# A change to a kernel

A Trainium2 kernel in raw Bass. Each change is traced through the code before it is run; then its result is given, and at the end why.

## The inputs

From the reference program:

~~~python
kernel_name = 'mk_audio_tower_d1_tok_audfeat512_r4_9bf9b0'
~~~

The reference program's inputs, by name, type and shape:

~~~text
x: float32 [32, 256, 64]
L0_tok_kernel: float32 [9, 64, 128]
L0_tok_bias: float32 [128]
L0_attn_in_proj_w: float32 [128, 644]
L0_attn_conv_w: float32 [384, 1, 4]
L0_attn_conv_b: float32 [384]
L0_attn_dt_bias: float32 [4]
L0_attn_A_log: float32 [4]
L0_attn_D_skip: float32 [4]
L0_attn_norm_w: float32 [256]
L0_attn_out_proj_w: float32 [256, 128]
L0_ffn_ln_in_g: float32 [128]
L0_ffn_ln_in_b: float32 [128]
L0_ffn_router_w: float32 [128, 16]
L0_ffn_router_b: float32 [16]
L0_ffn_ew1: float32 [16, 128, 512]
L0_ffn_eb1: float32 [16, 512]
L0_ffn_ew2: float32 [16, 512, 128]
L0_ffn_eb2: float32 [16, 128]
L0_ffn_sw1: float32 [128, 256]
L0_ffn_sb1: float32 [256]
L0_ffn_sw2: float32 [256, 128]
L0_ffn_sb2: float32 [128]
L0_ffn_ff_ln_g: float32 [128]
L0_ffn_ff_ln_b: float32 [128]
L0_ffn_ff_w1: float32 [128, 512]
L0_ffn_ff_b1: float32 [512]
L0_ffn_ff_w2: float32 [512, 128]
L0_ffn_ff_b2: float32 [128]
~~~

## The kernel

This version passes the check below. Parts that the changes do not touch are left out, as marked.

~~~python
import concourse.bass as bass
from concourse import mybir
from collections import namedtuple
from contextlib import ExitStack
Unit = namedtuple("Unit", "u n q")
def skewed(eng, body, units, turns=2):
    def unit(i, c):
        return Unit(turns * i + c, i + c // turns, c % turns)
    body(unit(0, 0), None, None)
    body(unit(0, 1), unit(0, 0), None)
    for c in range(turns):
        body(unit(0, c + 2), unit(0, c + 1), unit(0, c))
# ... lines 13 to 30 left out
def ahead(eng, front, back, units, lead, turns=2):
    def unit(i, c):
        return Unit(turns * i + c, i + c // turns, c % turns)
    def both(i, c):
# ... lines 35 to 48 left out
def later(eng, counter, value):
    if not isinstance(value, int) or value > 0:
        eng.wait_ge(counter, value)
def audio_tower(nc, x2, tok_kernel, tok_bias, in_proj, conv_w, conv_b, dt_bias, A_log, D_skip, norm_w,
# ... lines 53 to 56 left out
    i32 = mybir.dt.int32
# ... lines 58 to 60 left out
    ds = bass.ds
    SEQS, LIN, CIN, TAPS = 32, 256, 64, 9
    L = LIN - TAPS + 1
    F = 128
    CH = L // 2
    UNITS = SEQS // 2
    NCH = 2 * SEQS
    UT = 2 * L
    NH, HD, NS = 4, 64, 64
    DI = NH * HD
    KC = 4
    PADL = KC - 1
    E, DH, DSH = 16, 512, 256
    NF = DH // 128
    TEMP = 0.7
    EPS = 1e-5
    TOK_EPS = 1e-7
    LAM = 1.0 / (1.0 + TOK_EPS)
    T = SEQS * L
    BLK = 128
    NBLK = (2 * T) // BLK + E - 1
    CAP = (T // BLK + 1) * BLK
    SPARE = E + 1
    SLOTS = E * CAP + SPARE * BLK
# ... lines 85 to 88 left out
    GROUPS = [range(u, u + 2) for u in range(0, UNITS - 2, 2)] + [range(u, u + 1) for u in (UNITS - 2, UNITS - 1)]
    ROUTE_AT = [g[-1] + 4 for g in GROUPS[:-1]]
    EW = DH + NF + F
    x_slots = nc.dram_tensor("x_slots", (SLOTS, F + 1), fp32, kind="Internal").ap()
    y_tokens = nc.dram_tensor("y_tokens", (CH * 2 * NCH, F), fp32, kind="Internal").ap()
    ctx = ExitStack()
    with ctx:
        def sb(name, shape, dt=fp32):
            return ctx.enter_context(nc.sbuf_tensor(name, shape, dt))
# ... lines 98 to 123 left out
        b_s2 = sb("b_s2", [CH, F])
# ... lines 125 to 146 left out
        TABLE = sb("TABLE", [1, 6 * 128], i32)
        TAIL = sb("TAIL", [1, E], i32)
        st3 = sb("st3", [CH, 4, 6])
        mv3 = sb("mv3", [CH, 4, 2])
        ve3 = sb("ve3", [CH, 4])
        rs3 = sb("rs3", [CH, 4])
# ... lines 153 to 165 stand in the diff
        def take(parts, *shape):
            n = 1
# ... lines 168 to 171 left out
            assert pos[0] <= ARENA, pos[0]
# ... lines 173 to 224 left out
        ms = take(CH, 4)
# ... lines 226 to 269 left out
        slot_f = take(CH, 16)
# ... lines 271 to 308 left out
        psum = ctx.enter_context(nc.psum_tensor("psum", [128, 8, 512], fp32))
# ... lines 310 to 336 left out
        with nc.Block() as block:
# ... lines 338 to 356 left out
            def _(pool):
                nc.gpsimd.memset(zero_src[:, 0:F], 0.0)
                nc.gpsimd.memset(zero_src[:, F:F + 1].bitcast(i32), NO_ROW).then_inc(zeros_ready, 1)
                nc.gpsimd.memset(minus_half[:, :], -0.5)
# ... lines 361 to 367 stand in the diff
                nc.gpsimd.memset(ident[:, :], 0.0)
# ... lines 369 to 372 left out
                link(pool, pool_step, nc.gpsimd.iota(iota_r, pattern=[[CAP, E]], base=0, channel_multiplier=0))
# ... lines 374 to 407 left out
            def _(act):
# ... lines 409 to 418 left out
                for full, (hi, lo) in splits:
                    nc.scalar.activation(hi, full, ACT.Copy).then_inc(hi_ready, 1)
# ... lines 421 to 471 left out
        names = ("x_in0 x_in1 xT_psum hn_hi_ready xT_ready x_hi_ready convT_psum cT_ready conv_done tanh_done biased h_ready "
                 "stats_ready rstd_ready hn_ready hnT_psum hnT_ready pd_ready dtu_ready ip_ready ip_used "
                 "bc_psum bc_begun bc_used bct_ready nab_ready exp_ready dt_ready dec_ready px_ready xd_ready g_ready pb_ready scan_done "
                 "m_ready y_psum t_ready yg_ready sq_ready sq_summed po_ready pr_ready ms_ready rr_ready "
                 "po_used dve_link pool_link "
                 "spare_filled st_zeroed ve8_ready rs8_ready xst_ready hhT_psum hhT_ready lg_psum "
                 "lg_ready up_psum up_used ffn_scaled down_psum moe_ready staged mask_ready ranks_psum "
                 "slots_ready idx_ready seen_ready total_psum tail_ready entry_ready entry_psum "
                 "diff_ready gate_ready wload tails_filled")
        s = {n: sem("a_" + n) for n in names.split()}
        S = namedtuple("S", s)(**s)
# ... lines 483 to 489 stand in the diff
            return ROUTE_AT.index(t) if t in ROUTE_AT else None
        def chosen(t):
# ... lines 492 to 497 stand in the diff
            return slice(4 * F * u, 4 * F * (u + 1))
        with nc.Block() as block:
            x2t = x2.rearrange("(n p) c -> p n c", p=128)
            @block.sync
            def _(sp):
# ... lines 503 to 507 left out
                for dst, src in ((lng[:, :], ln_g), (lnb[:, :], ln_b), (rw[:, :], router_w),
                                 (rb[:, :], rows(router_b, CH)), (w_s1[:, :], sw1), (b_s1[:, :], sb1),
                                 (w_s2[:, :, :], sw2.rearrange("(c p) f -> p c f", p=128)),
                                 (b_s2[:, :], rows(sb2, CH)), (fg[:, :], ffg),
# ... lines 512 to 517 left out
                for n in range(SPARE):
                    sp.dma_start(x_slots[E * CAP + n * BLK:E * CAP + (n + 1) * BLK, :], zero_src[:, :])\
                        .then_inc(S.spare_filled, 16)
                for u in range(2, UNITS):
# ... lines 522 to 527 left out
                sp.wait_ge(S.ip_ready, 4 * UNITS)
                sp.wait_ge(S.pd_ready, UNITS)
# ... lines 530 to 532 left out
                sp.wait_ge(S.yg_ready, 2 * UNITS - 2)
                first_layers(LATE, E)
# ... lines 535 to 541 stand in the diff
                sp.wait_ge(S.spare_filled, 16 * SPARE)
                sp.wait_ge(S.wload, 16 * 5)
            @block.tensor
            def _(pe):
# ... lines 546 to 579 left out
                def dt_projection(b, t):
                    pe.wait_ge(S.hnT_ready, b + 1)
                    pe.wait_ge(S.tanh_done, b + 1)
                    later(pe, S.moe_ready, t - 3)
                    for j in range(4):
                        t0 = PADL + CH * (j % 2)
                        last = product(psum[0:CH, 1, 128 * j:128 * j + 128],
                                       [v[:, j // 2, t0:t0 + CH] for v in hnT2[b % 2]],
                                       [v[:, 516:644] for v in w_in2], True, True)
                    last.then_inc(S.pd_ready, 1)
                def bc_projection(b):
                    later(pe, S.ip_used, 4 * b)
                    product(psum[:, 3, 0:UT], [v[:, 512:640] for v in w_in2],
                            [v[:, :, PADL:] for v in hnT2[b % 2]], True, True).then_inc(S.bc_psum, 1)
                def projection(b, k, d):
# ... lines 595 to 599 left out
                    if k == 1:
                        pe.wait_ge(S.ip_used, 4 * b + 1)
                    if k == 2:
                        pe.wait_ge(S.bc_used, b + 1)
                    if k == 3:
                        pe.wait_ge(S.ip_used, 4 * b + 3)
                        if d is not None:
                            pe.wait_ge(S.up_used, 2 * d + 2)
# ... lines 608 to 611 left out
                    else:
                        for w in range(KC):
                            last = product(o, [v[:, w, part * 128:(part + 1) * 128] for v in w_tap2],
                                           [v[:, :, w:w + L] for v in hnT2[b % 2]], w == 0, w == KC - 1)
                    last.then_inc(S.ip_ready, 1)
                def x_rows(b):
                    pe.wait_ge(S.ip_used, 4 * b + 2)
                    later(pe, S.scan_done, 2 * b)
                    for j in range(4):
                        for k in range(2):
                            col = j * DI + k * 128
                            last = nc.tensor.transpose(psum[0:CH, 5 + col // 512,
                                                            col % 512:col % 512 + 128],
                                                       XT[b % 2][:, k, j * CH:(j + 1) * CH], ident[:, :])
# ... lines 626 to 632 stand in the diff
                    pe.wait_ge(S.bct_ready, c + 1)
                    t0 = n * L
                    nc.tensor.matmul(psum[0:CH, 4, 0:L], BT[c % 2][:, t0:t0 + CH], CT[c % 2][:, t0:t0 + L],
                                     start=True, stop=True)
                    nc.tensor.matmul(psum[0:CH, 4, L:L + CH], BT[c % 2][:, t0 + CH:t0 + L],
                                     CT[c % 2][:, t0 + CH:t0 + L], start=True, stop=True)\
                        .then_inc(S.g_ready, 1)
                def decays(c, n):
# ... lines 641 to 646 left out
                    for h in range(NH):
                        for k in range(2):
                            col = (h % 2) * L + k * CH
                            last = nc.tensor.transpose(psum[0:CH, 5 + h // 2, col:col + CH],
                                                       dec[c % 2][:, 2 * n + k, h:h + 1].to_broadcast([CH, CH]),
                                                       ident[0:CH, 0:CH])
                    last.then_inc(S.pb_ready, 1)
# ... lines 654 to 666 stand in the diff
                                                M1[:, h, :], start=False, stop=True)
# ... lines 668 to 673 stand in the diff
                                                    Yg[:, k, j * CH:(j + 1) * CH], w_out[:, k, :],
                                                    start=(k == 0), stop=(k == 1))
# ... lines 676 to 684 stand in the diff
                def hh_transposes(d, a, t):
                    pe.wait_ge(S.xst_ready, d + 1)
                    if a is not None:
                        pe.wait_ge(S.xT_ready, a + 1)
                    else:
                        pe.wait_ge(S.hnT_ready, UNITS)
# ... lines 691 to 696 left out
                def logits(d):
                    if d == 0:
                        pe.wait_ge(ld_ffn, 16 * 15)
                    pe.wait_ge(S.hhT_ready, d + 1)
                    for j in range(4):
                        last = nc.tensor.matmul(psum[0:CH, 0, j * E:(j + 1) * E],
                                                hhT[:, j * CH:(j + 1) * CH], rw[:, :], start=True, stop=True)
                    last.then_inc(S.lg_psum, 1)
                def shared_up(d, b):
                    if b is not None:
# ... lines 707 to 712 stand in the diff
                def shared_down(d, a, b):
                    if d == 0:
                        pe.wait_ge(S.ffn_scaled, 1)
                    pe.wait_ge(S.up_used, 2 * d + 2)
                    if a is not None:
                        pe.wait_ge(S.tanh_done, a + 1)
                    elif b is not None:
# ... lines 720 to 725 stand in the diff
                                                    SH[:, k, j * CH:(j + 1) * CH], w_s2[:, k, :],
                                                    start=(k == 0), stop=(k == 1))
                    last.then_inc(S.down_psum, 1)
                def ranks(m, d):
# ... lines 730 to 733 left out
                    later(pe, S.lg_ready, GROUPS[m][-1] + 1)
                    if m == len(GROUPS) - 1:
                        pe.wait_ge(S.slots_ready, m)
                    n = 4 * len(GROUPS[m])
# ... lines 738 to 741 left out
                                         start=False, stop=False)
# ... lines 743 to 749 stand in the diff
                    if b is not None: dt_projection(b, t); bc_projection(b)
                    if a is not None: x_transposes(a)
                    if b is not None: projection(b, 0, d)
                    if a is not None: conv(a, b)
                    if d is not None: hh_transposes(d, a, t)
                    if c is not None: mix(c, 0)
                    if a is not None: conv_rows(a)
                    if c is not None: scores(c, 1); decays(c, 1)
                    if m is not None: ranks(m, d)
# ... lines 759 to 778 stand in the diff
                last.then_inc(S.entry_psum, 1)
            @block.scalar
            def _(act):
                def x_copy(a):
                    act.wait_ge(S.xT_psum, a + 1)
                    later(act, S.convT_psum, a)
                    nc.scalar.activation(xT2[0][:, :, :], psum[:, 0, :].rearrange("p (b t) -> p b t", b=2),
                                         ACT.Copy).then_inc(S.x_hi_ready, 1)
                def convT_copy(a):
                    act.wait_ge(S.convT_psum, a + 1)
                    later(act, S.conv_done, a)
                    nc.scalar.activation(cT, psum[:, 1, 0:UT], ACT.Copy).then_inc(S.cT_ready, 1)
# ... lines 791 to 797 left out
                def relu(a):
                    act.wait_ge(S.biased, a + 1)
                    nc.scalar.activation(Hb[:, rows_of(a)], v_b, ACT.Relu).then_inc(S.h_ready, 1)
# ... lines 801 to 807 left out
                def normed(d):
                    act.wait_ge(S.rs8_ready, d + 1)
                    if d >= NXS:
                        act.wait_ge(scattered[d % NXS], 128 * (d // NXS))
                    for j in range(4):
                        last = nc.scalar.activation(x_st[d % NXS][0:CH, j, 0, 0:F],
                                                    Hb[:, 4 * F * d + j * F:4 * F * d + (j + 1) * F],
                                                    ACT.Identity, scale=rs8[:, 4 + j:5 + j], bias=nm2[:, j:j + 1])
                    last.then_inc(S.xst_ready, 1)
                def hnT_copy(a):
                    act.wait_ge(S.hnT_psum, a + 1)
                    later(act, S.ip_ready, 4 * (a - 1))
                    nc.scalar.activation(hnT2[a % 2][0][:, :, PADL:],
                                         psum[:, 0, 0:UT].rearrange("p (b t) -> p b t", b=2),
                                         ACT.Copy).then_inc(S.hn_hi_ready, 1)
                def silu(b, k):
# ... lines 824 to 828 left out
                    if what == "z":
                        nc.scalar.activation(Z[b % 2][:, part, :], i, ACT.Silu).then_inc(S.ip_used, 1)
                    else:
                        nc.scalar.activation(XT[b % 2][:, part, :], i, ACT.Silu, bias=cb[:, part:part + 1])\
                            .then_inc(S.ip_used, 1)
                def bc_begin(b):
                    act.wait_ge(S.bc_psum, b + 1)
                    later(act, S.bct_ready, b)
                    nc.scalar.activation(bc_sum.rearrange("p b t -> p (b t)"), psum[:, 3, 0:UT], ACT.Identity,
                                         scale=cw_bc[:, KC - 1:KC], bias=cb[:, 2:3]).then_inc(S.bc_begun, 1)
                def bc_silu(b):
                    act.wait_ge(S.bc_used, b + 1)
                    i = bc_sum.rearrange("p b t -> p (b t)")
                    nc.scalar.activation(BT[b % 2], i[0:64, :], ACT.Silu)
                    nc.scalar.activation(CT[b % 2], i[64:128, :], ACT.Silu).then_inc(S.bct_ready, 1)
                def square(c, n):
                    act.wait_ge(S.yg_ready, 2 * c + n + 1)
                    if n == 0:
                        later(act, S.pr_ready, c)
                    nc.scalar.activation(Sq[:, :, n * L:(n + 1) * L], Yg[:, :, n * L:(n + 1) * L],
                                         ACT.Square).then_inc(S.sq_ready, 1)
                def hhT_copy(d):
                    if d == 0:
                        act.wait_ge(ld_ffn, 16 * 15)
                    act.wait_ge(S.hhT_psum, d + 1)
                    nc.scalar.activation(hhT, psum[:, 0, 0:UT], ACT.Identity, scale=lng[:, 0:1],
                                         bias=lnb[:, 0:1]).then_inc(S.hhT_ready, 1)
                def stage(d):
                    act.wait_ge(S.xst_ready, d + 1)
                    if d < NXS:
                        act.wait_ge(S.st_zeroed, d + 1)
                    nc.scalar.activation(x_st[d % NXS][0:CH, :, :, F].bitcast(i32).rearrange("p j k -> p (j k)"),
                                         row_ids[:, 8 * d:8 * d + 8], ACT.Copy)
                    nc.scalar.activation(x_st[d % NXS][0:CH, :, 1, 0:F], x_st[d % NXS][0:CH, :, 0, 0:F],
                                         ACT.Copy).then_inc(S.staged, 1)
                def shared_silu(d):
                    later(act, S.down_psum, d)
                    for k in range(2):
# ... lines 867 to 882 stand in the diff
                    if d is not None: normed(d)
                    if b is not None: silu(b, 0)
                    if d is not None: stage(d)
                    if b is not None: bc_silu(b)
                    if a is not None: convT_copy(a)
                    if d is not None: hhT_copy(d)
                    if a is not None: tanh(a); relu(a)
                    if b is not None: silu(b, 1)
                    if c is not None: square(c, 0)
                    if b is not None: silu(b, 2)
                    if d is not None: shared_silu(d)
# ... lines 894 to 902 stand in the diff
            @block.gpsimd
            def _(pool):
                last_slot = pool.to_reg(SLOTS - 1)
                def add_bias(a):
                    pool.wait_ge(S.tanh_done, a + 1)
                    later(pool, S.h_ready, a)
                    nc.gpsimd.tensor_tensor(v_b.rearrange("p (j f) -> p j f", f=F),
                                            v_t.rearrange("p (j f) -> p j f", f=F),
                                            tokb[:, :].unsqueeze(1).broadcast_to([CH, 4, F]),
                                            ALU.add).then_inc(S.biased, 1)
                def exp_of(b):
                    pool.wait_ge(S.nab_ready, b + 1)
                    nc.gpsimd.tensor_tensor(ee, euler[0:CH, :], nab, ALU.pow).then_inc(S.exp_ready, 1)
# ... lines 916 to 922 left out
                def decay_of(b):
                    pool.wait_ge(S.dt_ready, b + 1)
                    later(pool, S.pb_ready, 2 * (b - 1))
                    link(pool, S.pool_link, nc.gpsimd.tensor_tensor(
                        dA, dt[b % 2], a_neg[:, :, :].rearrange("p j h -> p (j h)"), ALU.mult))
                    link(pool, S.pool_link, nc.gpsimd.tensor_tensor(ee2, euler[0:CH, :], dA, ALU.pow))
                    nc.gpsimd.tensor_tensor(dec[b % 2].rearrange("p j h -> p (j h)"), ee2, keep[:, :],
                                            ALU.mult).then_inc(S.dec_ready, 1)
                def gate(c, n):
                    pool.wait_ge(S.t_ready, 2 * c + n + 1)
                    if n == 0:
                        pool.wait_ge(S.ip_used, 4 * c + 4)
                        later(pool, S.po_ready, c)
                        later(pool, S.sq_ready, 2 * c)
                    nc.gpsimd.tensor_tensor(Yg[:, :, n * L:(n + 1) * L], Tg[:, :, n * L:(n + 1) * L],
                                            Z[c % 2][:, :, n * L:(n + 1) * L], ALU.mult)\
                        .then_inc(S.yg_ready, 1)
                def rr_of(c):
                    pool.wait_ge(S.ms_ready, c + 1)
                    nc.gpsimd.tensor_tensor(rr, ms, minus_half[0:CH, 0:4], ALU.pow).then_inc(S.rr_ready, 1)
                def rs8_of(c):
# ... lines 944 to 953 left out
                def scatter(u, js):
                    g = group_of(u)
                    if js[0] == 0:
                        pool.wait_ge(S.idx_ready, g + 1)
# ... lines 958 to 960 left out
                    for j in js:
                        for k in range(2):
# ... lines 963 to 972 stand in the diff
                    if v is not None and v < UNITS - 5: scatter(v, (2, 3))
                    if a is not None: add_bias(a)
                    if c is not None: gate(c, 0)
# ... lines 976 to 991 stand in the diff
            def _(dve):
# ... lines 993 to 1015 left out
                def dt_first(b):
# ... lines 1017 to 1026 left out
                def dt_rest(b):
# ... lines 1028 to 1039 left out
                def bc_taps(b):
                    dve.wait_ge(S.bc_begun, b + 1)
                    u = psum[:, 3, 0:UT].rearrange("p (b t) -> p b t", b=2)
                    for back in range(1, KC):
                        o = bc_sum[:, :, back:]
                        last = V.scalar_tensor_tensor(o, u[:, :, 0:L - back], cw_bc[:, KC - 1 - back:KC - back], o,
# ... lines 1046 to 1049 left out
                def x_scale(b):
                    dve.wait_ge(S.px_ready, b + 1)
                    dve.wait_ge(S.dt_ready, b + 1)
                    later(dve, S.y_psum, 2 * b)
                    V.tensor_tensor(Xd.rearrange("p j (h d) -> p (j h) d", d=HD),
                                    psum[0:CH, 5:7, :].rearrange("p k (g d) -> p (k g) d", d=HD),
                                    dt[b % 2].unsqueeze(2).broadcast_to([CH, 4 * NH, HD]),
# ... lines 1057 to 1062 stand in the diff
                            psum[0:CH, 5 + g, 0:2 * L], diag2.rearrange("p h t -> p (h t)"),
                            0.0, ALU.mult, ALU.add)
                def short_scans(c, n):
                    for h in range(NH):
                        col = (h % 2) * L + CH
                        last = V.tensor_tensor_scan(L1[:, h, :], psum[0:CH, 5 + h // 2, col:col + CH],
                                                    ident[0:CH, 0:CH], 0.0, ALU.mult, ALU.add)
                    last.then_inc(S.scan_done, 1)
                def decayed_scores(c, n):
                    w = 2 * c + n
                    dve.wait_ge(S.scan_done, w + 1)
                    dve.wait_ge(S.g_ready, w + 1)
                    later(dve, S.y_psum, w)
                    V.tensor_tensor(M0, L0, psum[0:CH, 4, 0:L].unsqueeze(1).broadcast_to([CH, NH, L]),
                                    ALU.mult)
                    V.tensor_tensor(M1, L1, psum[0:CH, 4, L:L + CH].unsqueeze(1)
                                    .broadcast_to([CH, NH, CH]), ALU.mult).then_inc(S.m_ready, 1)
                def skip_add(c, n):
                    w = 2 * c + n
                    dve.wait_ge(S.y_psum, w + 1)
                    if n == 0:
                        later(dve, S.yg_ready, 2 * c)
# ... lines 1085 to 1091 stand in the diff
                    V.tensor_tensor(Sq[:, 0, :], Sq[:, 0, :], Sq[:, 1, :], ALU.add)\
# ... lines 1093 to 1099 stand in the diff
                    dve.wait_ge(S.po_ready, c + 1)
                    for j in range(4):
                        row = Hb[:, 4 * F * c + j * F:4 * F * c + (j + 1) * F]
                        last = V.scalar_tensor_tensor(row, psum[0:CH, 7, j * F:(j + 1) * F],
                                                      rr[:, j:j + 1], row, ALU.mult, ALU.add)
                    last.then_inc(S.po_used, 1)
                def new_stats(c):
                    dve.wait_ge(S.po_used, c + 1)
# ... lines 1108 to 1117 left out
                    V.tensor_scalar(ve8[:, 0:4], var, EPS, None, ALU.add)
                    V.tensor_scalar(ve8[:, 4:8], var, 1.0 + EPS, EPS * EPS, ALU.mult, ALU.add)\
                        .then_inc(S.ve8_ready, 1)
                def logits(d):
                    dve.wait_ge(S.lg_psum, d + 1)
                    V.tensor_tensor(LG[:, 4 * E * d:4 * E * (d + 1)].rearrange("p (j e) -> p j e", e=E),
# ... lines 1124 to 1129 stand in the diff
                    over_e = lambda v: v.unsqueeze(2).broadcast_to([CH, n, E])
                    rev = rev_iota[0:CH, :].unsqueeze(1).broadcast_to([CH, n, E])
                    lg = LG[:, g.start * E:g.stop * E].rearrange("p (g e) -> p g e", e=E)
                    first, second = oh[:, 0:n, 0, :], oh[:, 0:n, 1, :]
                    kk, ll, kx = key[:, 0:n, :], lg2[:, 0:n, :], k1[:, 0:n]
                    if "first" in parts:
                        dve.wait_ge(S.lg_ready, GROUPS[m][-1] + 1)
# ... lines 1137 to 1140 left out
                        own(V.tensor_tensor(first, rev, over_e(kx), ALU.is_equal))
                        own(V.scalar_tensor_tensor(ll, first, -3.0e38, lg, ALU.mult, ALU.add))
                    if "second" in parts:
# ... lines 1144 to 1147 left out
                        own(V.tensor_tensor(second, rev, over_e(kx), ALU.is_equal))
                        V.tensor_tensor(mask[:, 0:n * E].rearrange("p (g e) -> p g e", e=E), first, second,
                                        ALU.add).then_inc(S.mask_ready, 1)
                def slots(m):
                    n = 4 * len(GROUPS[m])
                    dve.wait_ge(S.ranks_psum, m + 1)
                    V.tensor_tensor(slot[:, 0:n, :],
                                    psum[0:CH, 0, 128:128 + n * E].rearrange("p (g e) -> p g e", e=E),
                                    region[0:CH, :].unsqueeze(1).broadcast_to([CH, n, E]), ALU.add)\
# ... lines 1157 to 1162 left out
                    for k in range(2):
                        last = V.tensor_tensor(pick[:, 0:2 * n, :].rearrange("p (g k) e -> p g k e", k=2)[:, :, k, :],
# ... lines 1165 to 1180 stand in the diff
                        V.tensor_scalar(b_s2[:, :], b_s2[:, :], 0.25, None, ALU.mult)
# ... lines 1182 to 1184 left out
                    if c is not None: long_scans(c, 0)
                    if b is not None: dt_first(b)
                    if a is not None: x_rest(a)
                    if c is not None: short_scans(c, 0); decayed_scores(c, 0)
                    if b is not None: bc_taps(b)
                    if b is not None: dt_rest(b)
                    if c is not None: skip_add(c, 0); long_scans(c, 1); short_scans(c, 1); decayed_scores(c, 1)
                    if a is not None: stats(a)
# ... lines 1193 to 1209 stand in the diff
                V.tensor_scalar(rows_over, blocks, -float(BLK), float(CAP), ALU.mult, ALU.add)
                own(V.tensor_tensor_scan(cumP, blocks, blocks, 0.0, ALU.add, ALU.max))
                own(V.tensor_tensor(le, cumP.unsqueeze(1).broadcast_to([128, 2, E]),
                                    block_no[:, :].unsqueeze(2).broadcast_to([128, 2, E]), ALU.is_le))
                own(V.tensor_tensor(led, le, rows_over.unsqueeze(1).broadcast_to([128, 2, E]), ALU.mult))
                own(V.tensor_reduce(ends, le, AX.X, ALU.add))
                own(V.tensor_reduce(moved, led, AX.X, ALU.add))
                V.scalar_tensor_tensor(entry[:, 0:2], block_no[:, :], float(BLK), moved, ALU.mult, ALU.add)
# ... lines 1218 to 1221 left out
                V.tensor_tensor(lgv, lgv, m1[:, :].unsqueeze(2).broadcast_to([CH, NCH, E]), ALU.subtract)
# ... lines 1223 to 1227 left out
                own(V.reciprocal(VAL[:, 0, :], gsum))
# ... lines 1229 to 1238 stand in the diff
                at[0] = done
# ... lines 1240 to 1245 left out
        names = "xT_psum hT_ready w1_ready up_psum eh_ready down_psum yo_ready"
# ... lines 1247 to 1249 left out
        with nc.Block() as block:
            @block.sync
            def _(sp):
                def load(t):
                    row = sp.value_load(TABLE[0:1, ds(t.u + XROW, 1)], min_val=0, max_val=SLOTS - BLK)
                    later(sp, y_stored[t.q], 16 * t.n)
                    sp.dma_start(xb[t.q], x_slots[ds(row, BLK), :]).then_inc(x_here[t.q], 16)
                streamed(sp, load, NBLK, 8)
            @block.tensor
            def _(pe):
                def body(a, b, c):
# ... lines 1261 to 1276 left out
                    if c:
# ... lines 1278 to 1284 left out
                        last.then_inc(X.down_psum, 1)
# ... lines 1286 to 1298 left out
            def _(pool):
                last_row = pool.to_reg(CH * 2 * NCH - 1)
                def scatter(t):
                    pool.wait_ge(X.yo_ready, t.u + 1)
                    pool.sem_inc(pool_turns)
                    nc.gpsimd.indirect_dma_start(
                        out=y_tokens, out_offset=bass.IndirectOffsetOnAxis(ap=xb[t.q][:, F:F + 1].bitcast(i32), axis=0),
                        in_=YO[t.q], in_offset=None, bounds_check=last_row, oob_is_err=False)\
                        .then_inc(y_stored[t.q], 16)
# ... lines 1308 to 1311 left out
            def _(dve):
                def body(t, _, c):
                    if t:
# ... lines 1315 to 1317 left out
                        nc.vector.tensor_copy(w1_blk[t.q % 4], w1[:, ds(at, EW)]).then_inc(X.w1_ready, 1)
# ... lines 1319 to 1322 left out
                    if c:
                        dve.wait_ge(X.down_psum, c.u + 1)
# ... lines 1325 to 1333 left out
        with nc.Block() as block:
            outv = out.rearrange("(g p) f -> p g f", p=CH)
            @block.sync
            def _(sp):
# ... lines 1338 to 1350 left out
                for q in range(2):
                    sp.wait_ge(stored[q], 32 * (UNITS // 2))
# ... lines 1353 to 1373 left out
            def _(dve):
                step_begin, step = stepper(dve, D.dve_own)
                def mixture(a):
# ... lines 1377 to 1397 left out
                    nc.vector.tensor_scalar(ve3[:, :], mv3[:, :, 1], EPS, None, ALU.add).then_inc(D.ve_ready, 1)
# ... lines 1399 to 1405 left out
                def final(c):
                    dve.wait_ge(D.down_psum, c.u + 1)
# ... lines 1408 to 1419 left out
            def _(pe):
                def body(a, b, c):
# ... lines 1422 to 1428 left out
                    if c:
                        pe.wait_ge(D.up_used, 4 * c.u + 4)
# ... lines 1431 to 1436 left out
                        last.then_inc(D.down_psum, 1)
# ... lines 1438 to 1444 left out
            def _(act):
                def body(a, b, c):
                    if b:
# ... lines 1448 to 1454 left out
                        for k in range(NF):
# ... lines 1456 to 1458 left out
                            nc.scalar.activation(FH[:, k, :], psum[:, 1 + k, 0:UT], ACT.Silu,
                                                 bias=b_f1[:, k:k + 1]).then_inc(D.up_used, 1)
# ... lines 1461 to 1493 left out
~~~

## The check

Each version is built for the chip and then run in the instruction-level simulator with its race detector on. The run must end, and the outputs must be finite and agree with the reference within bounds. A version can fail by a data race, a semaphore race, a deadlock, NaN or inf, wrong values, a read of memory that it has not written, or a refusal by the build. The simulator fills memory that was never written with NaN and refuses most reads of bytes that still belong to an earlier tile.

## Change 1, to the kernel above

~~~diff
--- before.py
+++ after.py
@@ -153,13 +153,13 @@
         ve8 = sb("ve8", [CH, 8])
         rs8 = sb("rs8", [CH, 8])
         zero_src = sb("zero_src", [128, F + 1])
-        idx = [sb(f"idx{q}", [128, 16], i32) for q in range(2)]
+        idx = [sb(f"idx{q}", [128, 16], i32) for q in range(3)]
         seen = sb("seen", [CH, E])
         seen16 = sb("seen16", [CH, E], bf16)
         Hb = sb("Hb", [CH, NCH * F])
         MOE = sb("MOE", [CH, UNITS * 512])
         LG = sb("LG", [CH, NCH * E])
-        ARENA = 31536
+        ARENA = 31520
         arena_at = nc.sbuf_base
         arena = sb("arena", [128, ARENA])
         pos = [0]
@@ -361,7 +361,7 @@
                 nc.gpsimd.memset(euler[:, :], EXP1)
                 nc.gpsimd.memset(eps_row[:, :], EPS)
                 nc.gpsimd.memset(ones_col[:, :], 1.0)
-                for q in range(2):
+                for q in range(3):
                     nc.gpsimd.memset(idx[q][:, :], NO_ROW)
                 nc.gpsimd.memset(ones_sq[:, :], 1.0)
                 nc.gpsimd.memset(band, 1.0)
@@ -483,7 +483,7 @@
         x_in = (S.x_in0, S.x_in1)
         scattered = [sem(f"scattered{q}") for q in range(NXS)]
         chunks = (("x", 0, 2), ("x", 1, 2), ("z", 0, 3), ("z", 1, 3))
-        STEPS = UNITS + 6
+        LAST = UNITS - 1
         def at(t, lag):
             return t - lag if 0 <= t - lag < UNITS else None
         def routed(t):
@@ -492,6 +492,8 @@
             return [m for m in range(len(GROUPS) - 1) if t == GROUPS[m][-1] + 3]
         def routed_before(t):
             return len([m for m in ROUTE_AT if m < t])
+        def sums_bank(c):
+            return 1 if c >= LAST - 1 else 4
         def group_of(u):
             return [u in g for g in GROUPS].index(True)
         def rows_of(u):
@@ -535,7 +537,7 @@
                 sp.wait_ge(S.po_used, UNITS)
                 first_layers(0, LATE)
                 sp.wait_ge(S.tail_ready, 1)
-                for e in range(E):
+                for e in range(E // 2):
                     to = sp.value_load(TAIL[0:1, e:e + 1], min_val=0, max_val=E * CAP - BLK)
                     sp.dma_start(x_slots[ds(to, BLK), :], zero_src[:, :]).then_inc(S.tails_filled, 16)
                 sp.wait_ge(S.tails_filled, 16 * E)
@@ -626,7 +628,9 @@
                     last.then_inc(S.px_ready, 1)
                 def scores(c, n):
                     w = 2 * c + n
-                    if n == 0:
+                    if n == 0 and c == LAST:
+                        pe.wait_ge(S.m_ready, w)
+                    elif n == 0:
                         later(pe, S.ms_ready, c)
                     else:
                         pe.wait_ge(S.m_ready, w)
@@ -654,13 +658,16 @@
                 def mix(c, n):
                     w = 2 * c + n
                     pe.wait_ge(S.m_ready, w + 1)
-                    if n == 0:
+                    if c == LAST:
+                        pe.wait_ge(S.up_used, 2 * c - 2)
+                        pe.wait_ge(S.ip_used, 4 * c + (2, 4)[n])
+                    elif n == 0:
                         later(pe, S.po_used, c)
                     else:
                         pe.wait_ge(S.t_ready, w)
                     for h in range(NH):
                         p, k = (h % 2) * 64, h // 2
-                        o = psum[p:p + 64, 7, k * L:(k + 1) * L]
+                        o = psum[p:p + 64, 2 + n if c == LAST else 7, k * L:(k + 1) * L]
                         nc.tensor.matmul(o, Xd[:, 2 * n, h * HD:(h + 1) * HD], M0[:, h, :],
                                          start=True, stop=False)
                         last = nc.tensor.matmul(o[:, CH:L], Xd[:, 2 * n + 1, h * HD:(h + 1) * HD],
@@ -668,6 +675,8 @@
                     last.then_inc(S.y_psum, 1)
                 def output(c):
                     pe.wait_ge(S.yg_ready, 2 * c + 2)
+                    if c == LAST:
+                        pe.wait_ge(S.po_used, c)
                     for j in range(4):
                         for k in range(2):
                             last = nc.tensor.matmul(psum[0:CH, 7, j * F:(j + 1) * F],
@@ -676,9 +685,13 @@
                     last.then_inc(S.po_ready, 1)
                 def row_sums(c):
                     pe.wait_ge(S.sq_summed, c + 1)
-                    pe.wait_ge(S.m_ready, 2 * c + 2)
-                    for j in range(4):
-                        last = nc.tensor.matmul(psum[0:CH, 4, 480 + j:481 + j],
+                    if c >= LAST - 1:
+                        pe.wait_ge(S.moe_ready, LAST - 1)
+                        later(pe, S.ms_ready, c)
+                    else:
+                        pe.wait_ge(S.m_ready, 2 * c + 2)
+                    for j in range(4):
+                        last = nc.tensor.matmul(psum[0:CH, sums_bank(c), 480 + j:481 + j],
                                                 Sq[:, 0, j * CH:(j + 1) * CH], ones_col[:, :],
                                                 start=True, stop=True)
                     last.then_inc(S.pr_ready, 1)
@@ -707,6 +720,7 @@
                         pe.wait_ge(S.ip_used, 4 * b + 3)
                     else:
                         later(pe, S.up_used, 2 * d)
+                        pe.wait_ge(S.t_ready, 2 * UNITS)
                     for k in range(2):
                         nc.tensor.matmul(psum[:, 2 + k, 0:UT], w_s1[:, k * 128:(k + 1) * 128], hhT,
                                          start=True, stop=True).then_inc(S.up_psum, 1)
@@ -720,6 +734,7 @@
                         pe.wait_ge(S.dtu_ready, b + 1)
                     else:
                         later(pe, S.moe_ready, d)
+                        pe.wait_ge(S.ms_ready, UNITS)
                     for j in range(4):
                         for k in range(2):
                             last = nc.tensor.matmul(psum[0:CH, 1, j * F:(j + 1) * F],
@@ -743,7 +758,7 @@
                     nc.tensor.matmul(o.rearrange("p (g e) -> p g e", e=E),
                                      ones_sq[:, 0:CH], seen16[:, :].unsqueeze(1).broadcast_to([CH, n, E]),
                                      start=False, stop=True).then_inc(S.ranks_psum, 1)
-                for t in range(STEPS):
+                for t in range(UNITS):
                     a, b, c, d = at(t, 0), at(t, 1), at(t, 2), at(t, 3)
                     m = routed(t)
                     if c is not None: decays(c, 0); scores(c, 0)
@@ -759,20 +774,56 @@
                     if d is not None: logits(d)
                     if b is not None: projection(b, 1, None); projection(b, 2, None); x_rows(b)
                     if d is not None: shared_up(d, b)
-                    if d == UNITS - 1: ranks(len(GROUPS) - 1, d)
                     if c is not None: mix(c, 1)
                     if b is not None: projection(b, 3, d)
                     if d is not None: shared_down(d, a, b)
                     if c is not None: output(c)
                     if a is not None: hn_transposes(a, d, t)
                     if c is not None: row_sums(c)
+                p, q, r = LAST - 2, LAST - 1, LAST
+                m = len(GROUPS) - 3
+                dt_projection(r, UNITS)
+                decays(q, 0); scores(q, 0)
+                projection(r, 0, p)
+                hh_transposes(p, None, UNITS)
+                bc_projection(r)
+                logits(p)
+                projection(r, 1, None)
+                mix(q, 0)
+                decays(q, 1); scores(q, 1)
+                ranks(m, p)
+                x_rows(r)
+                mix(q, 1)
+                decays(r, 0)
+                projection(r, 2, None)
+                shared_up(p, r)
+                scores(r, 0)
+                projection(r, 3, p)
+                shared_down(p, None, r)
+                decays(r, 1)
+                output(q)
+                mix(r, 0)
+                scores(r, 1)
+                row_sums(q)
+                mix(r, 1)
+                output(r); row_sums(r)
+                hh_transposes(q, None, UNITS + 2)
+                logits(q)
+                shared_up(q, None)
+                ranks(m + 1, q)
+                shared_down(q, None, None)
+                hh_transposes(r, None, UNITS + 3)
+                logits(r)
+                shared_up(r, None)
+                ranks(m + 2, r)
+                shared_down(r, None, None)
                 pe.wait_ge(S.seen_ready, len(GROUPS))
                 pe.wait_ge(S.lg_ready, UNITS)
-                pe.wait_ge(S.moe_ready, UNITS)
                 nc.tensor.matmul(psum[:, 0, 0:E], ones_sq[:, :], seen16[:, :], start=True, stop=True)\
                     .then_inc(S.total_psum, 1)
                 pe.wait_ge(S.entry_ready, 1)
                 pe.wait_ge(S.up_used, 2 * UNITS)
+                pe.wait_ge(S.moe_ready, UNITS)
                 for n in range(6):
                     last = nc.tensor.transpose(psum[0:1, 1 + n // 4, n % 4 * 128:(n % 4 + 1) * 128],
                                                entry[:, n:n + 1], ident[:, :])
@@ -867,16 +918,13 @@
                         act.wait_ge(S.up_psum, 2 * d + k + 1)
                         nc.scalar.activation(SH[:, k, :], psum[:, 2 + k, 0:UT], ACT.Silu,
                                              bias=b_s1[:, k:k + 1]).then_inc(S.up_used, 1)
-                def shared_out(d):
-                    act.wait_ge(S.down_psum, d + 1)
-                    nc.scalar.activation(MOE[:, rows_of(d)], psum[0:CH, 1, :], ACT.Copy).then_inc(S.moe_ready, 1)
                 def residual_input(d):
                     act.wait_ge(S.rs8_ready, d + 1)
                     for j in range(4):
                         h = Hb[:, 4 * F * d + j * F:4 * F * d + (j + 1) * F]
                         nc.scalar.activation(h, h, ACT.Identity, scale=r1p[:, 4 * d + j:4 * d + j + 1],
                                              bias=nmr[:, 4 * d + j:4 * d + j + 1])
-                for t in range(STEPS):
+                for t in range(UNITS):
                     a, b, c, d = at(t, 0), at(t, 1), at(t, 2), at(t, 3)
                     if b is not None: bc_begin(b)
                     if a is not None: x_copy(a)
@@ -894,9 +942,37 @@
                     if a is not None: norm(a)
                     if c is not None: square(c, 1)
                     if b is not None: silu(b, 3)
-                    if d is not None: shared_out(d)
                     if a is not None: hnT_copy(a)
                     if d is not None: residual_input(d)
+                p, q, r = LAST - 2, LAST - 1, LAST
+                normed(p)
+                silu(r, 0)
+                bc_begin(r)
+                hhT_copy(p)
+                stage(p)
+                silu(r, 1)
+                square(q, 0)
+                bc_silu(r)
+                square(q, 1)
+                silu(r, 2)
+                shared_silu(p)
+                silu(r, 3)
+                residual_input(p)
+                square(r, 0); square(r, 1)
+                normed(q)
+                hhT_copy(q)
+                stage(q)
+                shared_silu(q)
+                residual_input(q)
+                normed(r)
+                hhT_copy(r)
+                stage(r)
+                shared_silu(r)
+                residual_input(r)
+                act.wait_ge(S.tail_ready, 1)
+                for e in range(E // 2, E):
+                    to = act.value_load(TAIL[0:1, e:e + 1], min_val=0, max_val=E * CAP - BLK)
+                    act.dma_start(x_slots[ds(to, BLK), :], zero_src[:, :]).then_inc(S.tails_filled, 16)
                 act.wait_ge(S.diff_ready, 1)
                 nc.scalar.activation(LG[:, :], LG[:, :], ACT.Exp, scale=1.0 / TEMP)
                 nc.scalar.activation(e2, gsum, ACT.Exp, scale=1.0 / TEMP).then_inc(S.gate_ready, 1)
@@ -963,10 +1039,10 @@
                             col = 8 * (u - GROUPS[g][0]) + 2 * j + k
                             nc.gpsimd.indirect_dma_start(
                                 out=x_slots, out_offset=bass.IndirectOffsetOnAxis(
-                                    ap=idx[g % 2][:, col:col + 1], axis=0),
+                                    ap=idx[g % 3][:, col:col + 1], axis=0),
                                 in_=x_st[u % NXS][:, j, k, :], in_offset=None,
                                 bounds_check=last_slot, oob_is_err=False).then_inc(scattered[u % NXS], 16)
-                for t in range(STEPS):
+                for t in range(UNITS):
                     a, b, c, u, v = at(t, 0), at(t, 1), at(t, 2), at(t, 5), at(t, 6)
                     early = u is not None and u < UNITS - 5
                     if b is not None: exp_of(b)
@@ -976,16 +1052,28 @@
                     if b is not None: decay_of(b)
                     if a is not None: rstd_of(a)
                     if c is not None: gate(c, 1)
-                    if c == UNITS - 1: scatter(UNITS - 4, (0, 1))
                     if early: scatter(u, (0,))
                     if c is not None: rr_of(c)
-                    if c == UNITS - 1: scatter(UNITS - 4, (2,))
                     if early: scatter(u, (1,))
                     if c is not None: rs8_of(c)
-                    if u == UNITS - 5: scatter(u, range(4))
-                scatter(UNITS - 4, (3,))
-                for u in range(UNITS - 3, UNITS):
-                    scatter(u, range(4))
+                p, q, r = LAST - 2, LAST - 1, LAST
+                exp_of(r)
+                scatter(LAST - 5, (2, 3))
+                decay_of(r)
+                scatter(LAST - 4, (0,))
+                gate(q, 0)
+                scatter(LAST - 4, (1, 2, 3))
+                gate(q, 1)
+                scatter(LAST - 3, range(4))
+                rr_of(q)
+                gate(r, 0); gate(r, 1)
+                rs8_of(q)
+                rr_of(r)
+                scatter(p, (0,))
+                rs8_of(r)
+                scatter(p, (1, 2, 3))
+                scatter(q, range(4))
+                scatter(r, range(4))
                 for q in range(NXS):
                     pool.wait_ge(scattered[q], 128 * len(range(q, UNITS, NXS)))
             @block.vector
@@ -1057,6 +1145,7 @@
                                     ALU.mult).then_inc(S.xd_ready, 1)
                 def long_scans(c, n):
                     dve.wait_ge(S.pb_ready, 2 * c + n + 1)
+                    later(dve, S.m_ready, 2 * c + n)
                     for g in range(2):
                         V.tensor_tensor_scan(
                             L0.rearrange("p h t -> p (h t)")[:, g * 2 * L:(g + 1) * 2 * L],
@@ -1085,7 +1174,7 @@
                     for k in range(2):
                         last = V.scalar_tensor_tensor(
                             Tg[:, k, n * L:(n + 1) * L], XT[c % 2][:, k, n * L:(n + 1) * L], d_col[:, k:k + 1],
-                            psum[:, 7, k * L:(k + 1) * L], ALU.mult, ALU.add)
+                            psum[:, 2 + n if c == LAST else 7, k * L:(k + 1) * L], ALU.mult, ALU.add)
                     last.then_inc(S.t_ready, 1)
                 def sum_squares(c):
                     dve.wait_ge(S.sq_ready, 2 * c + 2)
@@ -1093,7 +1182,7 @@
                         .then_inc(S.sq_summed, 1)
                 def mean_squares(c):
                     dve.wait_ge(S.pr_ready, c + 1)
-                    V.tensor_scalar(ms, psum[0:CH, 4, 480:484], 1.0 / DI, EPS, ALU.mult, ALU.add)\
+                    V.tensor_scalar(ms, psum[0:CH, sums_bank(c), 480:484], 1.0 / DI, EPS, ALU.mult, ALU.add)\
                         .then_inc(S.ms_ready, 1)
                 def residual(c):
                     dve.wait_ge(S.rr_ready, c + 1)
@@ -1124,6 +1213,12 @@
                                     psum[0:CH, 0, 0:4 * E].rearrange("p (j e) -> p j e", e=E),
                                     rb[:, :].unsqueeze(1).broadcast_to([CH, 4, E]),
                                     ALU.add).then_inc(S.lg_ready, 1)
+                def shared_out(d):
+                    dve.wait_ge(S.down_psum, d + 1)
+                    V.tensor_tensor(MOE[:, rows_of(d)].rearrange("p (j f) -> p j f", f=F),
+                                    psum[0:CH, 1, :].rearrange("p (j f) -> p j f", f=F),
+                                    b_s2[:, :].unsqueeze(1).broadcast_to([CH, 4, F]), ALU.add)\
+                        .then_inc(S.moe_ready, 1)
                 def choose(m, parts):
                     n = 4 * len(GROUPS[m])
                     g = slice(4 * GROUPS[m][0], 4 * GROUPS[m][0] + n)
@@ -1165,16 +1260,16 @@
                                                oh[:, 0:n, k, :], slot[:, 0:n, :], ALU.mult)
                     own(last)
                     own(V.tensor_reduce(slot_f[:, 0:2 * n], pick[:, 0:2 * n, :], AX.X, ALU.add))
-                    for u in (GROUPS[m - 2] if m > 1 else ()):
+                    for u in (GROUPS[m - 3] if m > 2 else ()):
                         dve.wait_ge(scattered[u % NXS], 128 * (u // NXS + 1))
-                    V.tensor_copy(idx[m % 2][0:CH, 0:2 * n], slot_f[:, 0:2 * n]).then_inc(S.idx_ready, 1)
+                    V.tensor_copy(idx[m % 3][0:CH, 0:2 * n], slot_f[:, 0:2 * n]).then_inc(S.idx_ready, 1)
                 V.memset(factor[:, :, 0:1], 0.0)
                 for k in range(NK):
                     V.memset(coef[:, :, k:k + 1], 1.0 / ((2 * (NK - 1 - k) + 1) * 4 ** (NK - 1 - k)))
                 for q in range(NXS):
                     V.memset(x_st[q].rearrange("p j k f -> p (j k f)")[96:128, :], 0.0)\
                         .then_inc(S.st_zeroed, 1)
-                for t in range(STEPS):
+                for t in range(UNITS):
                     a, b, c, d = at(t, 0), at(t, 1), at(t, 2), at(t, 3)
                     if t == 3:
                         dve.wait_ge(ld_ffn, 16 * 15)
@@ -1193,17 +1288,47 @@
                     if d is not None: logits(d)
                     if m is not None: slots(m)
                     for n in chosen(t): choose(n, ("first",))
-                    if d == UNITS - 1: choose(len(GROUPS) - 1, ("first", "second")); slots(len(GROUPS) - 1)
                     if c is not None: skip_add(c, 1)
                     if b is not None: x_scale(b)
+                    if d is not None: shared_out(d)
                     if c is not None: sum_squares(c)
                     for n in chosen(t): choose(n, ("second",))
                     if a is not None: hn_rest(a)
                     if c is not None: mean_squares(c); residual(c)
                     if c is not None: new_stats(c)
+                p, q, r = LAST - 2, LAST - 1, LAST
+                m = len(GROUPS) - 3
+                both = ("first", "second")
+                dt_first(r)
+                long_scans(q, 0); short_scans(q, 0); decayed_scores(q, 0)
+                dt_rest(r)
+                logits(p); choose(m, both)
+                long_scans(q, 1); short_scans(q, 1)
+                skip_add(q, 0)
+                slots(m)
+                decayed_scores(q, 1)
+                x_scale(r)
+                bc_taps(r)
+                skip_add(q, 1)
+                long_scans(r, 0); short_scans(r, 0)
+                sum_squares(q)
+                decayed_scores(r, 0)
+                long_scans(r, 1); short_scans(r, 1)
+                shared_out(p)
+                decayed_scores(r, 1)
+                mean_squares(q)
+                skip_add(r, 0)
+                residual(q)
+                skip_add(r, 1)
+                new_stats(q)
+                sum_squares(r); mean_squares(r); residual(r); new_stats(r)
+                logits(q); choose(m + 1, both); slots(m + 1)
+                shared_out(q)
+                logits(r); choose(m + 2, both); slots(m + 2)
                 dve.wait_ge(S.total_psum, 1)
                 own(V.tensor_copy(cnt, psum[:, 0, 0:E]))
                 V.tensor_tensor(TAIL[:, :], cnt[0:1, :], region[0:1, :], ALU.add).then_inc(S.tail_ready, 1)
+                shared_out(r)
                 own(V.tensor_scalar(t0_, cnt, (BLK - 1) / 2.0, 1.0 / BLK, ALU.add, ALU.mult))
                 own(V.tensor_scalar(t1_, t0_, 8388608.0, None, ALU.add))
                 own(V.tensor_scalar(blocks, t1_, -8388608.0, None, ALU.add))
@@ -1229,10 +1354,6 @@
                 V.tensor_tensor(VAL[:, 1, :], e2, VAL[:, 0, :], ALU.mult)
                 V.tensor_copy(w1.rearrange("p (e h) -> p e h", e=E)[:, :, DH:DH + NF],
                               b_e1[:, :].rearrange("p (e k) -> p e k", e=E))
-                dve.wait_ge(S.moe_ready, UNITS)
-                for u in range(UNITS):
-                    v = MOE[:, rows_of(u)].rearrange("p (j f) -> p j f", f=F)
-                    V.tensor_tensor(v, v, b_s2[:, :].unsqueeze(1).broadcast_to([CH, 4, F]), ALU.add)
         def stepper(eng, counter):
             at = [0]
             def begin(done):
~~~

### Trace

1. The hunks in order.
 - `idx` grows from 2 to 3 buffers of [128,16] i32; ARENA 31536 to 31520; the memset loop covers 3.
 - STEPS is replaced by `LAST = 15`; `sums_bank` gives bank 1 for c of 14 and 15, else bank 4.
 - The tail fills split: e 0..7 on sync, 8..15 on scalar, one semaphore `tails_filled`.
 - PE: waits change in scores, mix, output, row_sums, shared_up and shared_down; a hand-written tail follows t < 16; mix of unit 15 uses banks 2 and 3.
 - ACT: `shared_out` is removed and a tail is added. Pool: idx modulo 3 and a tail.
 - DVE: `long_scans` gains a wait, Tg reads bank 2+n for unit 15, `shared_out` arrives with the b_s2 add, a tail is added, and the final MOE loop goes.

2. Space. The third idx takes 16*4 = 64 bytes per partition. ARENA loses 16 fp32 = 64 bytes. The net is zero. Whether `take` still fits 31520 is decided by `assert pos[0] <= ARENA` over lines left out; the cut equals the growth exactly.

3. Groups. UNITS = 16: GROUPS are (0,1),(2,3),...,(12,13),(14),(15), nine in all. In the tail m = 6 covers units 12 and 13, m+1 = 7 covers 14, m+2 = 8 covers 15. ROUTE_AT = g[-1]+4 = 5,7,9,11,13,15,17,18. The loop t < 16 routes m = 0..5 at 5..15; 6, 7 and 8 are in the tail. `chosen(t)` is t = 4,6,...,14 for m 0..5, and 16 for m = 6, outside the loop and inside the tail's `choose(m, both)`. Counts agree on PE and DVE: ranks 6, 7, 8 against slots 6, 7, 8.

4. Units at the loop's end. At t = 15: a = 15, b = 14, c = 13, d = 12. The tail owes b = 15, c = 14 and 15, d = 13, 14, 15. With p = 13, q = 14, r = 15, PE has dt_projection(15), projections 0..3, x_rows(15), mix of 14 and 15, and hh/logits/shared for 13, 14, 15. Pool scatters: at t = 15 u = 10 is early (10 < 11), giving (0),(1); v = 9. The tail does unit 10 (2,3), 11, 12, 13, 14, 15. The order is complete.

5. idx modulo 3. Slots(m) waits on units of GROUPS[m-3] before overwriting idx[m%3]. For m = 8 that is GROUPS[5], units 10 and 11. `128 * (u // NXS + 1)` may be passed exactly when scatters of a later unit on the same semaphore are held back; a later unit u+NXS could have begun. normed(u+NXS) waits on 128*(u//NXS+1), and scatter needs it, so counts cannot mix. That closes.

6. ip_used for unit 15. mix(15,0) waits 4*15+2 = 62 and mix(15,1) waits 64: projections use banks by k; k=0 and 2 plausibly bank 2, k=1 and 3 bank 3, from the waits `4*b+1`. In ACT order: silu 0, silu 1, silu 2, silu 3. Bank 2's last reader before mix(15,0) is shared_silu(13) half 0. up_used 2*15-2 = 28 = both halves of units 0..13. But projection(15,2) sits before shared_up(13), and projection(15,3) follows it, waiting up_used 2*13+2 = 28. Is bank 3 then shared by shared_up half 1 and k=3? shared_up(13, 15) waits ip_used 4*15+3 = 63, silu(15,2) done. ACT order: silu(r,2), shared_silu(p), silu(r,3). Consistent. bc_projection(15) writes bank 3 and must wait ip_used 60; ACT bc_begin follows silu(15,0). projection(15,1) waits ip_used 61: k==1 waits only ip_used 4*b+1, while k==2 waits bc_used 61's counterpart. So k=1 cannot be in bank 3; k=2 is in bank 3, k=3 follows `ip_used 4*b+3`, which is also bank 3 or awaits silu 2. Line 595-599, the bank choice, is left out.

7. Bank 2/3 question: is mix(15,0) into bank 2 safe from all silus? If k=0,1 are in bank 2 and 2,3 in bank 3, ip_used 62 covers bank 2 and 64 covers bank 3, which is the pattern of (2,4). up_used 28 covers both. It closes. Afterwards shared_up(14) waits t_ready 32: skip_add(15,1) done. It closes.

8. Cross-engine cycle check. PE: bc_projection(15) after hh_transposes(13), logits(13) next. ACT: normed(13), silu(15,0), bc_begin, hhT_copy(13), stage, silu(15,1), square(14,0), bc_silu. DVE: dt_first, scans(14,0), dt_rest, logits(13), choose(6), scans(14,1), skip_add(14,0), slots(6), decayed_scores(14,1), x_scale, bc_taps.
 PE mix(14,0) needs m_ready 29, done before logits; po_used 14 was done in the t = 15 residual(13). decays(14,1) writes banks 5 and 6 after scan_done 29. scores(14,1) waits m_ready 29. ranks(6) needs mask_ready 7, after choose: fine. x_rows(15) waits ip_used 62 and scan_done 30; DVE reaches short_scans(14,1) before slots(6). mix(14,1) needs m_ready 30 and t_ready 29: fine. decays(15,0) needs x_scale's xd_ready and dec. xd_ready comes from x_scale(15), which waits y_psum 30, mix(14,1), already issued before decays(15,0). But DVE's x_scale precedes bc_taps; projection(15,2) comes after decays(15,0) and waits bc_used 16: bc_taps follows x_scale. ACT square(14,0) needs yg_ready 29 from gate(14,0), after skip_add(14,0): fine.

9. long_scans(15,0) needs pb_ready 31 and m_ready 30: present. decayed_scores(15,0) needs g_ready 31 from scores(15,0), after shared_up(13,15), which needs ip_used 63, silu(15,2). ACT before it: bc_silu (bc_used), square(14,1) needs gate(14,1) needs skip_add(14,1), which precedes. sum_squares(14) precedes decayed_scores(15,0) and needs square(14,1): fine. scores(15,0) waits m_ready 30. Then long_scans(15,1) needs decays(15,1), after shared_down(13), which waits up_used 28 and dtu_ready 16. Fine; shared_out(13) then follows.
 Bank 4: scores(15,0) at n == 0 drops the ms_ready wait since sums for 14 go to bank 1; sums for 13 in bank 4 were read by mean_squares(13), before decayed_scores(14,0), so m_ready 30 covers it.

10. Bank 1 sums. row_sums(14) waits moe_ready 14: shared_out(13) read bank 1. mean_squares(14) then follows decayed_scores(15,1) on DVE; PE's mix(15,0), scores(15,1) precede row_sums(14). decayed_scores(15,1) needs scores(15,1), which waits m_ready 31: fine. row_sums(15) waits ms_ready 15; shared_down(14) waits ms_ready 16. Closed.
 output(15) waits po_used 15 from residual(14), which needs rr_of(14): Pool rr_of(q) follows scatter(12). scatter(12) needs idx_ready 7, slots(6), earlier on DVE. gate(15,·) waits ip_used 64. Square(15,0) waits pr_ready 15. sum_squares(15) fine. rs8_of(14) after gates of 15: needs new_stats(14), which follows skip_add(15,1). Fine.
 Sq of 14 is overwritten only after pr_ready 15. Yg of 15 waits po_ready 15 and sq_ready 30.

11. Tails end. `tails_filled` increments come from two queues; the only wait is 16*16 = 256, the full sum, so order does not matter. The ACT fill waits tail_ready, which follows total_psum, needing seen_ready 9 and lg_ready 16. Bank 0 matmul after ranks(8): seen after slots. The sync engine waits `S.po_used, UNITS` then loads first layers before the tail; no change. Do tail fills overwrite scattered rows or race with the scatters? Sync previously did the same fills under tail_ready alone; the zero rows lie from region+cnt, above the used slots of each expert, and BLK rows can run past CAP only if cnt > CAP-BLK; T/BLK*BLK+BLK = CAP, cnt ≤ T, so it stays inside.

12. b_s2: scaled by 0.25 at t == 3 after ld_ffn (line 1181 region, `V.tensor_scalar(b_s2[:, :], b_s2[:, :], 0.25...)`). shared_out(0) is at t = 3 later on the same DVE. Previously w_s2 is scaled and signalled by ffn_scaled. Same-engine read-after-write of b_s2: shared_down(0) waits ffn_scaled 1 and shared_out waits down_psum 1; if ffn_scaled rides at or after the b_s2 scaling, it is ordered. Many DVE instructions and waits sit between; the lines 1182-1184 are left out. The kernel's `long_scans` new wait on m_ready likewise orders L0.
 MOE's former ACT writes move to DVE; the final stage is another Block, so its reads are ordered. entry transposes wait moe_ready 16, shared_out(15) after TAIL. cnt read of bank 0 before. lgv work unaffected.

13. shared_down at t ≤ 15 uses bank 1 after tanh(a). At t, DVE shared_out(d) precedes hn_rest; dt_projection waits `moe_ready, t - 3`: at t = 16, 13 = units 0..12, satisfied. PE conv's use of bank 1 at t+1 (a) needs moe_ready: convT is line 546-579, unseen, but dt_projection precedes it in queue order with moe_ready t-3. At t = 15 no gap. Within loop: hn_rest(a) waits hnT path, no cycle.

14. Weighing. No wait lacks a supplier; counts meet. The riskiest access is mix of unit 15 into banks 2 and 3, closed by `pe.wait_ge(S.ip_used, 4 * c + (2, 4)[n])` with up_used 28. Residual risk lies in the bank map and the unseen b_s2 signalling. The forecast is a pass.

Verdict before the run: it passes the check (chance of passing: 71 in 100).

### Result

The version passed the check. It also gave the right result on a Trainium2 chip.

## Why change 1 passed

A near version failed with a data race:

~~~text
RaceCondition: Single-core race (core 0)
WRITE(arena) without proper synchronization with prior op READ(arena) which is DVE instruction #1157, but this WRITE is only synchronized with DVE instructions through #1155.
Prior Instruction I-7328 : DVE TensorTensor wait:S[a_y_psum]>=30 out=[dt.float32@arena_set+2240:[[31520, 124], [1, 992]]] in=[dt.float32@arena_set+752:[[31520, 124], [1, 992]], dt.float32@psum_set+2048:[[4096, 124], [0, 4], [1, 248]]] op=AluOpType.mult 
[cut]
~~~

From that version to this one:

~~~diff
--- before.py
+++ after.py
@@ -808,10 +808,10 @@
                 mix(r, 1)
                 output(r); row_sums(r)
-                hh_transposes(q, None, UNITS + 1)
+                hh_transposes(q, None, UNITS + 2)
                 logits(q)
                 shared_up(q, None)
                 ranks(m + 1, q)
                 shared_down(q, None, None)
-                hh_transposes(r, None, UNITS + 2)
+                hh_transposes(r, None, UNITS + 3)
                 logits(r)
                 shared_up(r, None)
@@ -1146,4 +1146,5 @@
                 def long_scans(c, n):
                     dve.wait_ge(S.pb_ready, 2 * c + n + 1)
+                    later(dve, S.m_ready, 2 * c + n)
                     for g in range(2):
                         V.tensor_tensor_scan(
~~~

The tightest place is reuse of `L0` by the last unit. In `decayed_scores`, the `M0` product reads `L0` and carries no increment; only the following `M1` product does `.then_inc(S.m_ready, 1)`. The loop has `skip_add(c, 0); long_scans(c, 1)`, and `skip_add` waits on `y_psum`, which `mix` raises only after `m_ready`. That protected the earlier kernel.

The tail issues `decayed_scores(r, 0)` and then `long_scans(r, 1)` with no `skip_add` between them. `pb_ready` does not help: PE issues `decays(r, 1)` before `mix(r, 0)`, so reaching 32 does not imply `m_ready` 31. Unit q is covered, because its `decays(q, 1)` follows `mix(q, 0)`. The closing line is `later(dve, S.m_ready, 2 * c + n)`: 31 for c = 15, n = 1.

The near version lacks it. The message names a TensorTensor waiting `S[a_y_psum]>=30`, which is `decayed_scores` at w = 30. It reads arena 752 (4*248 = 992 wide) and PSUM 2048 = bank 4. The later write's own line is cut, but the next write of `L0` in the printed tail is the scan of `long_scans(r, 1)`, and the added wait stands right before it. The two changed `hh_transposes` calls cannot matter to it: PE issues them after `output(r)`, which waits for `yg_ready` 32 and so for `skip_add(r, 1)`, later on DVE than that scan. The rule comes from the message: an overwrite on DVE of what DVE itself has read, by an instruction that does not itself read those bytes (as this scan does not read `L0`), must be ordered by a wait or an explicit drain. Whether that race harms a chip is not run.

The trace in hindsight. The forecast was right. No conclusion is false here, but step 6 has two wrong details. Its opening guess, k = 0 and 2 in bank 2 and k = 1 and 3 in bank 3, does not fit the printed waits, and the step itself withdraws it. Its "bc_used 61's counterpart" is `bc_used` 16 in the code, as step 8 has it. The deciding reason was barely reached: step 9 followed `long_scans(15,1)` only to `decays(15,1)`, and step 12 said in passing that the new wait "orders L0" without tracing 31. Step 14 named the bank 2 and 3 `mix` as riskiest, though the near run broke on `L0`. Step 6 guessed the bank of each projection, and steps 8 (`decays` waits), 12 (`b_s2` signalling) and 13 (conv) leaned on left-out lines. The result settles those doubts for the checker and for this chip run, along with the arena size in step 2.

To carry over. When a hand-written tail moves a consumer's wait (here `skip_add`) away from between a buffer's read and its next overwrite on the same engine, check whether any remaining wait there still implies that read's completion, instance by instance.
